# A change to a kernel

A Trainium2 kernel in raw Bass. Each change is traced through the code before it is run; then its result is given, and at the end why.

## The inputs

From the reference program:

~~~python
kernel_name = 'mk_prb_d4_jaxref_r8_e63c30'
~~~

The reference program's inputs, by name, type and shape:

~~~text
L0_attn_x: float32 [4, 1024, 128]
L0_attn_W: float32 [128, 128]
L0_attn_bias: float32 [128]
L0_ffn_W_r: float32 [128, 128]
L0_ffn_W_k: float32 [128, 128]
L0_ffn_W_v: float32 [128, 128]
L0_ffn_mu_r: float32 [128]
L0_ffn_mu_k: float32 [128]
L1_attn_qkv: float32 [128, 3, 16, 64]
L1_attn_out_w: float32 [16, 64, 128]
L1_attn_rpe_bias: float32 [16, 256]
L1_ffn_gate_w: float32 [128, 8]
L1_ffn_gate_b: float32 [8]
L1_ffn_w1: float32 [8, 128, 512]
L1_ffn_b1: float32 [8, 512]
L1_ffn_w2: float32 [8, 512, 128]
L1_ffn_b2: float32 [8, 128]
L1_ffn_ln_g: float32 [128]
L1_ffn_ln_b: float32 [128]
L2_attn_Wq: float32 [128, 128]
L2_attn_Wk: float32 [128, 128]
L2_attn_Wv: float32 [128, 128]
L2_attn_Wo: float32 [128, 128]
L2_ffn_router_w: float32 [128, 8]
L2_ffn_router_b: float32 [8]
L2_ffn_w1: float32 [8, 128, 512]
L2_ffn_b1: float32 [8, 512]
L2_ffn_w2: float32 [8, 512, 128]
L2_ffn_b2: float32 [8, 128]
L2_ffn_ow1: float32 [128, 512]
L2_ffn_ob1: float32 [512]
L2_ffn_ow2: float32 [512, 128]
L2_ffn_ob2: float32 [128]
L3_attn_conv_w: float32 [128, 1, 3]
L3_attn_maa_x: float32 [128]
L3_attn_maa_w: float32 [128]
L3_attn_maa_k: float32 [128]
L3_attn_maa_v: float32 [128]
L3_attn_maa_r: float32 [128]
L3_attn_maa_g: float32 [128]
L3_attn_maa_w1: float32 [128, 160]
L3_attn_maa_w2: float32 [5, 32, 128]
L3_attn_time_decay: float32 [128]
L3_attn_decay_w1: float32 [128, 64]
L3_attn_decay_w2: float32 [64, 128]
L3_attn_Wr: float32 [128, 128]
L3_attn_Wk: float32 [128, 128]
L3_attn_Wv: float32 [128, 128]
L3_attn_Wg: float32 [128, 128]
L3_attn_Wo: float32 [128, 128]
L3_attn_ln_w: float32 [128]
L3_attn_ln_b: float32 [128]
L3_attn_gate_w: float32 [128, 128]
L3_attn_gate_b: float32 [128]
L3_ffn_W_r: float32 [128, 128]
L3_ffn_W_k: float32 [128, 128]
L3_ffn_W_v: float32 [128, 128]
L3_ffn_mu_r: float32 [128]
L3_ffn_mu_k: float32 [128]
~~~

## The kernel

This version passes the check below. Parts that the changes do not touch are left out, as marked.

~~~python
import concourse.bass as bass
from concourse import mybir
from contextlib import ExitStack
import numpy as np
F32 = mybir.dt.float32
BF16 = mybir.dt.bfloat16
U32 = mybir.dt.uint32
I32 = mybir.dt.int32
ALU = mybir.AluOpType
ACT = mybir.ActivationFunctionType
AX = mybir.AxisListType
P = 128
B, T = 4, 1024
N = B * T
NT = N // P
TT = T // P
CH = 512
CT = CH // P
# ... lines 19 to 23 left out
    def sb(self, name, shape, dt=F32):
        return self.ctx.enter_context(self.nc.sbuf_tensor(f"{self.tag}_{name}", shape, dt))
    def ps(self, name, shape=(P, CH), dt=F32):
        return self.ctx.enter_context(self.nc.psum_tensor(f"{self.tag}_{name}", list(shape), dt))
    def sem(self, name):
        s = self.nc.alloc_semaphore(f"{self.tag}_{name}")
        self.sems.append(s)
        return s
# ... lines 32 to 35 left out
def load_columns(sp, sem, dst, src, lo=0, hi=None):
    hi = hi or src.shape[1]
# ... lines 38 to 42 left out
    ph = Phase(nc, "init")
# ... lines 44 to 66 left out
def layernorm(nc, G, tag, loads=None):
    ph = Phase(nc, tag)
    X, XNT = G["X"], G["XNT"]
    stats = ph.sb("stats", [P, NT, 6])
    mean = ph.sb("mean", [P, NT])
    half = ph.sb("half", [P, NT])
# ... lines 73 to 77 left out
    XR = G["XR"]
# ... lines 79 to 130 left out
def channel_mix(nc, G, tag, wr, wk, wv, mu_r, mu_k, attn=None):
    ph = Phase(nc, tag)
    X, XNT = G["X"], G["XNT"]
# ... lines 134 to 148 left out
        ph.sem(n) for n in names)
    with nc.Block() as block:
        @block.vector
        def _(dve):
# ... lines 153 to 157 left out
            with dve.Fori(0, B) as b:
# ... lines 159 to 177 left out
                for h in range(2):
                    c = b * 2 + h
                    dve.wait_ge(tr_done, c + 1)
                    xv = X[:, bass.ds(b * TT + h * CT, CT), :]
# ... lines 182 to 194 left out
        def _(pe):
# ... lines 196 to 199 left out
            pe.sem_inc(x_done, 2)
            with pe.Fori(0, B) as b:
# ... lines 202 to 210 left out
                for h in range(2):
                    c = b * 2 + h
                    pe.wait_ge(k2_done, c + 1)
                    pe.matmul(psr[h][:, :], wv, k2[:, h, :], start=True, stop=True).then_inc(v_done, 1)
# ... lines 215 to 221 left out
def tables(nc, G, rpe, slopes, tab1, qstack, ktail):
    ph = Phase(nc, "tab")
    K = P - 1
# ... lines 225 to 232 left out
    made, scanned, filled, cut, stored = (ph.sem(n) for n in ("made", "scanned", "filled", "cut", "stored"))
    with nc.Block() as block:
        @block.gpsimd
        def _(pool):
# ... lines 237 to 241 left out
            pool.memset(t1[:, 0:K], -30000.0).then_inc(made, 1)
        @block.vector
        def _(dve):
            dve.wait_ge(made, 1)
            dve.tensor_tensor_scan(t1[:, K:K + S], rpe, zero[:, 0:S], 0.0, ALU.add, ALU.add).then_inc(scanned, 1)
            dve.tensor_scalar(t2[:, :], dist[:, :], slopes, None, ALU.mult).then_inc(cut, 1)
            dve.wait_ge(scanned, 1)
            dve.tensor_scalar(t1[:, K + S:K + T], zero[:, S:T], t1[:, K + S - 1:K + S], None,
                              ALU.add).then_inc(filled, 1)
            dve.wait_ge(cut, 1)
            dve.tensor_copy(tail[:, 3, :], t2[:, :]).then_inc(cut, 1)
            dve.wait_ge(cut, 2)
            dve.tensor_tensor(rest[:, :], t2[:, :], tail[:, 3, :], ALU.subtract).then_inc(cut, 1)
            dve.wait_ge(cut, 3)
            dve.tensor_copy(tail[:, 4, :], rest[:, :]).then_inc(cut, 1)
            dve.wait_ge(cut, 4)
            dve.tensor_tensor(tail[:, 5, :], rest[:, :], tail[:, 4, :], ALU.subtract).then_inc(filled, 1)
        @block.sync
        def _(sp):
            sp.wait_ge(filled, 2)
            sp.dma_start(tab1, t1[:, :]).then_inc(stored, 16)
            for b in range(B):
                sp.dma_start(qstack[b * H:(b + 1) * H, 72:78, :], qtail[:, :, :]).then_inc(stored, 16)
                sp.dma_start(ktail[b * H:(b + 1) * H, :, :], tail[:, :, :]).then_inc(stored, 16)
            sp.wait_ge(stored, 16 * (1 + 2 * B))
# ... lines 267 to 295 stand in the diff
    rsum, rinv = ph.sb("rsum", [P, U]), ph.sb("rinv", [P, U])
    pS = [ph.ps(f"S{i}") for i in range(NB)]
# ... lines 298 to 458 stand in the diff
                for t in range(CT):
# ... lines 460 to 526 stand in the diff
        def _(act):
            def project_v(p, s, half):
# ... lines 529 to 656 stand in the diff
    ph.end()
def alibi_split(nc, G, wq, wk, wv, V9, qstack, kparts, scale):
    ph = Phase(nc, "a2s")
    XNT = G["XNT"]
    QF, KF, RQ, RK, vT = (ph.sb(n, [P, T]) for n in ("QF", "KF", "RQ", "RK", "vT"))
    parts = ph.sb("parts", [P, 2, 3, T], BF16)
    pQ, pK, pV, pW = (ph.ps(n, (P, T)) for n in ("Q", "K", "V", "W"))
    q_ps, k_ps, v_ps, f_sb, k_sb, v_sb, w_ps, w_sb = (
        ph.sem(n) for n in ("qps", "kps", "vps", "fsb", "ksb", "vsb", "wps", "wsb"))
    high, rest, stored, ones_set, passed = (ph.sem(n) for n in ("high", "rest", "stored", "onesset", "passed"))
    HU = V9.shape[2]
    STORES = 16 * 12
    QR, KR = qstack.shape[1], kparts.shape[1]
    with nc.Block() as block:
        @block.tensor
        def _(pe):
            with pe.Fori(0, B) as b:
                for ps, w, done in ((pQ, wq, q_ps), (pK, wk, k_ps), (pV, wv, v_ps)):
                    if ps is pQ:
                        pe.wait_ge(rest, b * 6 + 6)
                    for half in range(2):
                        ins = pe.matmul(ps[:, half * CH:(half + 1) * CH], w,
                                        XNT[:, b, 1 + half * CH:1 + (half + 1) * CH], start=True, stop=True)
                    ins.then_inc(done, 1)
                pe.wait_ge(v_sb, b + 1)
                pe.wait_ge(w_sb, b + 1)
                for j in range(TT):
# ... lines 684 to 686 left out
        def _(act):
            with act.Fori(0, B) as b:
                act.wait_ge(q_ps, b + 1)
                act.activation(QF[:, :], pQ[:, :], ACT.Copy, scale=scale).then_inc(f_sb, 1)
                act.wait_ge(k_ps, b + 1)
                act.copy(KF[:, :], pK[:, :]).then_inc(f_sb, 1)
                act.wait_ge(stored, (b + 1) * STORES)
                act.wait_ge(f_sb, b * 2 + 1)
                act.copy(parts[:, 0, 0, :], QF[:, :]).then_inc(high, 1)
                act.wait_ge(f_sb, b * 2 + 2)
                act.copy(parts[:, 1, 0, :], KF[:, :]).then_inc(high, 1)
                act.wait_ge(v_ps, b + 1)
                act.copy(vT[:, :], pV[:, :]).then_inc(v_sb, 1)
        @block.vector
        def _(dve):
            dve.sem_inc(rest, 6)
            dve.sem_inc(w_sb, 1)
            with dve.Fori(0, B) as b:
                for s, F, R in ((0, QF, RQ), (1, KF, RK)):
                    dve.wait_ge(high, b * 2 + s + 1)
                    dve.tensor_tensor(R[:, :], F[:, :], parts[:, s, 0, :], ALU.subtract).then_inc(rest, 1)
                    dve.wait_ge(rest, b * 6 + s * 3 + 7)
                    dve.tensor_copy(parts[:, s, 1, :], R[:, :]).then_inc(rest, 1)
                    dve.wait_ge(rest, b * 6 + s * 3 + 8)
                    dve.tensor_tensor(parts[:, s, 2, :], R[:, :], parts[:, s, 1, :], ALU.subtract).then_inc(rest, 1)
                dve.wait_ge(w_ps, b + 1)
                for h in range(2):
                    for g in range(4):
                        src = pW[:, h * CH:(h + 1) * CH].rearrange("p (t g u d) -> p g u t d", t=CT, g=4, u=HU)
# ... lines 716 to 723 left out
        def _(sp):
            sp.sem_inc(stored, STORES)
            with sp.Fori(0, B) as b:
                for a in range(3):
                    if a == 0:
                        sp.wait_ge(high, b * 2 + 1)
                    else:
                        sp.wait_ge(rest, b * 6 + 7 + a)
                    for c in range(3):
                        dst = bass.AP(qstack.tensor, (b * 16 * QR + a * 24 + c * 8) * T, [[QR * T, 16], [T, 8], [1, T]])
                        sp.dma_start(dst, parts[:, 0, a, :]).then_inc(stored, 16)
# ... lines 735 to 743 left out
def alibi_attention(nc, G, V9, qstack, kparts, ktail):
    ph = Phase(nc, "a2")
    HU = V9.shape[2]
    IT = V9.shape[1]
    MR = 72
    mix = G["XR"][:, :, :].rearrange("p a b -> p (a b)").rearrange("p (i t c) -> p i t c", i=IT, t=TT)
    QS = [ph.sb(f"QS{u}", [P, T], BF16) for u in range(HU)]
    KS = [ph.sb(f"KS{u}", [P, T], BF16) for u in range(HU)]
    identb, maskq, maskk = (ph.sb(n, [P, P], BF16) for n in ("identb", "maskq", "maskk"))
    Vg = ph.sb("Vg", [P, HU, TT, 32])
    NP = 4
    PT = ph.sb("PT", [P, NP, CH])
# ... lines 756 to 759 left out
    rinv = ph.sb("rinv", [P, 2, CT, HU])
    pS = [ph.ps(f"S{i}") for i in range(2)]
    pE = [ph.ps(f"E{i}") for i in range(2)]
    pO = [ph.ps(f"O{i}") for i in range(2)]
# ... lines 764 to 766 left out
    U = len(sunits)
    HELD = 3
    zeroed, consts = ph.sem("zeroed"), ph.sem("consts")
# ... lines 770 to 772 left out
    s_ps, s_max, m_all, m_ps, m_sb, m_part, m_row = (
        ph.sem(n) for n in ("sps", "smax", "mall", "mps", "msb", "mpart", "mrow"))
    e_ps, e_sb, weighed, v_sb = (ph.sem(n) for n in ("eps", "esb", "weighed", "vsb"))
    passed, passed_pe = ph.sem("passed"), ph.sem("passedpe")
    o_sb, t_ps, r_inv, t_used = (ph.sem(n) for n in ("osb", "tps", "rinvs", "tused"))
    def loops(eng, body):
        with eng.Fori(0, IT - 1) as it:
            body(it, False)
        body(IT - 1, True)
    with nc.Block() as block:
        @block.gpsimd
        def _(pool):
# ... lines 785 to 788 left out
            pool.tensor_copy(identb[:, :], G["ident"][:, :]).then_inc(consts, 1)
# ... lines 790 to 796 left out
            def values(it, u):
                pool.tensor_copy(Vg[:, u, :, 0:9], V9[:, bass.ds(it, 1), u, :, :]
                                 .rearrange("p o t d -> p (o t) d")).then_inc(v_sb, 1)
            def split(h, s):
                pool.wait_ge(m_sb, h + 1)
                pool.sem_inc(passed, 1)
                pool.tensor_copy(mrow[:, s, 0, :], minus[:, :]).then_inc(m_part, 1)
                pool.wait_ge(m_part, h * 3 + 1)
                pool.tensor_tensor(res[:, :], minus[:, :], mrow[:, s, 0, :], ALU.subtract).then_inc(m_part, 1)
                pool.wait_ge(m_part, h * 3 + 2)
                pool.sem_inc(passed, 1)
                pool.tensor_copy(mrow[:, s, 1, :], res[:, :]).then_inc(m_part, 1)
                pool.wait_ge(m_part, h * 3 + 3)
                pool.tensor_tensor(mrow[:, s, 2, :], res[:, :], mrow[:, s, 1, :], ALU.subtract).then_inc(m_row, 1)
# ... lines 811 to 823 left out
        def _(sp):
            def load(it, u):
                h = it * HU + u
                sp.dma_start(QS[u][0:MR + 6, :], bass.AP(qstack.tensor, h * (MR + 6) * T, [[T, MR + 6], [1, T]]))\
                  .then_inc(stack_in[u], 16)
                sp.dma_start(KS[u][0:MR, :], bass.AP(kparts.tensor, h * 24 * T, [[0, 3], [T, 24], [1, T]]))\
                  .then_inc(stack_in[u], 16)
                sp.dma_start(KS[u][MR:MR + 6, :], bass.AP(ktail.tensor, h * 6 * T, [[T, 6], [1, T]]))\
                  .then_inc(stack_in[u], 16)
# ... lines 833 to 937 left out
            def body(it, last):
                for u in range(HU):
                    for n, (c, j) in enumerate(eunits):
                        at = (it * HU + u) * U + n
                        off = max(0, j * P - c * CH)
                        act.wait_ge(e_ps, at + 1)
                        act.wait_ge(weighed, at + 1)
                        act.activation(PT[:, n % NP, off:CH], pE[n % 2][:, off:CH], ACT.Exp).then_inc(e_sb, 1)
                        if n == (1 if u == 0 else 0) and not (last and u == HU - 1):
                            rows(it * HU + u + 1)
# ... lines 948 to 965 left out
            def normalise(it, c):
                v = pX[1 - c][:, :].rearrange("p (t u d) -> p t u d", t=CT, u=HU)
                dve.wait_ge(t_ps, 2 * it + c + 1)
                dve.reciprocal(rinv[:, c, :, :], v[:, :, :, 8]).then_inc(r_inv, 1)
                dve.wait_ge(r_inv, 2 * it + c + 1)
                out = (mix[:, it, c * CT:(c + 1) * CT, :] if isinstance(it, int) else
                       mix[:, bass.ds(it, 1), c * CT:(c + 1) * CT, :].rearrange("p o t c -> p (o t) c"))
                dve.tensor_tensor(out.rearrange("p t (u d) -> p t u d", u=HU), v[:, :, :, 0:8],
                                  rinv[:, c, :, :].unsqueeze(3).to_broadcast([P, CT, HU, 8]), ALU.mult).then_inc(t_used, 1)
            def body(it, last):
                for u in range(HU):
                    h = it * HU + u
                    ahead = not (last and u + 2 >= HU)
                    for k in range(U):
                        if ahead:
                            maximum(h + 2, u % 2, k)
                        if u == HU - 1 and k == 6:
                            empty(it, 0, CT)
                        if u == HU - 1 and k == U - HELD:
                            empty(it, 1, U)
                    if ahead:
                        join(h + 2, u % 2)
                for c in range(2):
                    normalise(it, c)
# ... lines 990 to 996 left out
    ph = Phase(nc, "a2o")
    X = G["X"]
    mix = G["XR"][:, :, :].rearrange("p a b -> p (a b)").rearrange("p (i t c) -> p i t c", i=4 * B, t=TT)
    rows = ph.sb("rows", [P, 2, CT, 4, 32])
    mT = ph.sb("mT", [P, 2, CH])
    pT = [ph.ps(f"T{i}") for i in range(2)]
    pY = [ph.ps(f"Y{i}") for i in range(2)]
    r_sb, t_ps, t_sb, y_ps, y_sb = (ph.sem(n) for n in ("rsb", "tps", "tsb", "yps", "ysb"))
    chunks = NT // CT
# ... lines 1006 to 1008 left out
            def turn(c):
                if c >= 2:
                    pe.wait_ge(t_sb, c - 1)
                pe.wait_ge(r_sb, c + 1)
                for j in range(CT):
                    ins = pe.transpose(pT[c % 2][:, j * P:(j + 1) * P],
                                       rows[:, c % 2, j, :, :].rearrange("p g d -> p (g d)"), G["ident"][:, :])
                ins.then_inc(t_ps, 1)
# ... lines 1017 to 1051 left out
    ph = Phase(nc, tag)
    X, XNT = G["X"], G["XNT"]
# ... lines 1054 to 1067 left out
    on = ph.sb("on", [P, CT, P])
    pU = [ph.ps(f"U{i}") for i in range(3)]
    pY = [ph.ps(f"Y{i}") for i in range(2)]
    pR = ph.ps("R")
# ... lines 1072 to 1218 left out
    ph = Phase(nc, tag)
    X, XNT, XR = G["X"], G["XNT"], G["XR"]
# ... lines 1221 to 1229 left out
        ph.sb(n, [P, NT]) for n in ("eid", "rank", "valid", "inval", "spare", "slot", "scf", "gaf", "tmp"))
# ... lines 1231 to 1243 left out
    const, zeroed, scattered, loaded, stored, ob_in = (
        ph.sem(n) for n in ("const", "zeroed", "scattered", "loaded", "stored", "obin"))
# ... lines 1246 to 1248 left out
        ph.sem(n) for n in ("slots", "btps", "btsb", "up", "actup", "down", "actdown", "ytps", "ytsb", "valid"))
# ... lines 1250 to 1432 left out
def wkv(nc, G, tag, w):
    ph = Phase(nc, tag)
    X, XNT = G["X"], G["XNT"]
    HK = 8
    GN_EPS = 1e-5 * 64
    dx, x5, t5a, xa, xb = (ph.sb(n, [P, T]) for n in ("dx", "x5", "t5a", "xa", "xb"))
# ... lines 1439 to 1442 left out
    Sb = ph.sb("Sb", [P, 2, T + 1])
# ... lines 1444 to 1451 left out
    def loops(eng, body):
        with eng.Fori(0, B - 1) as b:
            body(b, False)
        body(B - 1, True)
# ... lines 1456 to 1459 left out
    with nc.Block() as block:
# ... lines 1461 to 1561 left out
        def _(act):
# ... lines 1563 to 1569 left out
            def body(b, last):
# ... lines 1571 to 1594 left out
        def _(dve):
# ... lines 1596 to 1610 left out
            def body(b, last):
# ... lines 1612 to 1657 left out
                step("g2", dve.tensor_scalar(xb[:, :], xa[:, :], w["ln_w"], w["ln_b"], ALU.mult, ALU.add))
                step("gn", dve.tensor_tensor(xa[:, :], xb[:, :], g[:, :], ALU.mult))
                dve.wait_ge(S("o_ps"), b + 1)
                xv = X[:, bass.ds(b * TT, TT), :]
# ... lines 1662 to 1665 left out
    ph = Phase(nc, "fin")
# ... lines 1667 to 1673 left out
def pack(inputs):
    a = {k: np.asarray(v) for k, v in inputs.items()}
    cols, at = [[], [], []], {}
# ... lines 1677 to 1680 left out
        at[name] = (part, sum(c.shape[1] for c in cols[part]), m.shape[1])
# ... lines 1682 to 1715 left out
    w2 = a["L3_attn_maa_w2"]
# ... lines 1717 to 1725 left out
    rows = np.stack([a["L1_ffn_ln_g"], a["L1_ffn_ln_b"], a["L2_ffn_ob2"]])
    return [np.ascontiguousarray(np.concatenate(c, 1)) for c in cols] + [np.ascontiguousarray(rows)], at
def build(nc, x, wts, rows, out, at, stages="0f1g23h"):
    with ExitStack() as ctx:
        def sb(name, shape, dt=F32):
            return ctx.enter_context(nc.sbuf_tensor(name, shape, dt))
        G = dict(X=sb("X", [P, NT, P]), XNT=sb("XNT", [P, B, TP]), XR=sb("XR", [P, NT, P]),
                 WA=sb("WA", [P, max(wts[0].shape[1], wts[2].shape[1])]), ident=sb("ident", [P, P]),
# ... lines 1734 to 1736 left out
        G["WB"] = inner.enter_context(nc.sbuf_tensor("WB", [P, wts[1].shape[1]], F32))
        def w(name, rows=P):
            part, lo, n = at[name]
            return (G["WA"], G["WB"], G["WA"])[part][0:rows, lo:lo + n]
        constants(nc, G, wts, at["rpe"][1])
        if "0" in stages:
            layernorm(nc, G, "n0")
            channel_mix(nc, G, "l0", w("L0W_r"), w("L0W_k"), w("L0W_v"), w("L0mu_r"), w("L0mu_k"), (w("W0"), w("b0")))
        layernorm(nc, G, "n1", lambda sp: sp.wait_ge(G["in1"], G["in1_n"]))
        tab1 = nc.dram_tensor("tab1", [16, P - 1 + T], F32).ap()
        qstack = nc.dram_tensor("qstack", [B * 16, 78, T], BF16).ap()
        ktail = nc.dram_tensor("ktail", [B * 16, 6, T], BF16).ap()
        tables(nc, G, w("rpe", 16), w("slopes", 16), tab1, qstack, ktail)
# ... lines 1750 to 1756 stand in the diff
            ybuf = nc.dram_tensor("slot_out", [8 * 160 + 1, P], F32).ap()
            moe_capacity(nc, G, "f2", w("rw"), w("rb", 8), w("x1"), w("xb1"), w("x2"), w("xb2"), w("ow1"), w("ob1"),
                         w("ow2"), rows, buf, ybuf)
        if "2" in stages:
            kparts = nc.dram_tensor("kparts", [B * 16, 24, T], BF16).ap()
            with nc.sbuf_tensor("V9", [P, 4 * B, 4, TT, 9], F32) as V9:
                alibi_split(nc, G, w("L2q"), w("L2k"), w("L2v"), V9, qstack, kparts, 8 ** -0.5)
                alibi_attention(nc, G, V9, qstack, kparts, ktail)
                alibi_out(nc, G, w("L2o"))
        inner.close()
        in3 = nc.alloc_semaphore("in3")
        layernorm(nc, G, "n3", lambda sp: sp.wait_ge(in3, load_columns(sp, in3, G["WA"], wts[2])))
        if "3" in stages:
            names = ("conv_w maa_x maa_w maa_k maa_v maa_r maa_g time_decay ln_w ln_b gate_b maa_w1 maa_w2 decay_w1 decay_w2 "
                     "Wr Wk Wg Wo gate_w Wv8 mean8 pick").split()
# ... lines 1772 to 1777 left out
def kernel(**inputs):
# ... lines 1779 to 1781 left out
    packed, at = pack(inputs)
# ... lines 1783 to 1789 left out
~~~

## The check

Each version is built for the chip and then run in the instruction-level simulator with its race detector on. The run must end, and the outputs must be finite and agree with the reference within bounds. A version can fail by a data race, a semaphore race, a deadlock, NaN or inf, wrong values, a read of memory that it has not written, or a refusal by the build. The simulator fills memory that was never written with NaN and refuses most reads of bytes that still belong to an earlier tile.

## Change 1, to the kernel above

~~~diff
--- before.py
+++ after.py
@@ -267,29 +267,27 @@
     ph.end()
 def attention(nc, G, wq_all, wk_all, wv_all, wo_all, tab, scale, w1, w2):
     ph = Phase(nc, "a1")
-    X, XNT = G["X"], G["XNT"]
+    X, XNT, XR = G["X"], G["XNT"], G["XR"]
     HG = 2
     D = P // HG
-    NG = wq_all.shape[1] // P
+    NG = 8
     IT = NG * B
     U = HG * TT
     K = P - 1
-    units = [(u, i) for u in range(HG) for i in range(TT)]
-    chunks = [(n, c) for n, (u, i) in enumerate(units) for c in range(i // CT + 1)]
+    chunks = [(i, c, u) for i in range(TT) for c in range(i // CT + 1) for u in range(HG)]
+    turns = [(i, u, c) for i in range(TT) for u in range(HG) for c in range(i // CT + 1)]
     R = len(chunks)
-    last = {n: k for k, (n, c) in enumerate(chunks)}
-    joined = [n for n, (u, i) in enumerate(units) if i >= CT]
+    chunk_at = {key: k for k, key in enumerate(chunks)}
+    turn_at = {key: k for k, key in enumerate(turns)}
+    JOIN = HG * (TT - CT)
+    HALF = R // 2
     NB = 3
     wq, wk, wv, wo = ph.sb("wq", [P, P]), ph.sb("wk", [P, P]), ph.sb("wv", [P, P]), ph.sb("wo", [P, P])
-    tb = ph.sb("tb", [P, HG, T])
-    xb = ph.sb("xb", [P, T])
-    Qf, Kf = ph.sb("Qf", [P, T]), ph.sb("Kf", [P, T])
-    parts = [ph.sb(f"parts{n}", [P, 3, T], BF16) for n in "qk"]
-    QS = [ph.sb(f"QS{s}", [P, HG, 2, T], BF16) for s in range(2)]
-    KS = ph.sb("KS", [P, HG, 3, T], BF16)
-    NPB = 4
-    Pb = G["XR"][:, :, :].rearrange("p (s k) d -> p s (k d)", s=NPB)
-    Sb, PT = w1.rearrange("p (n s t) -> p n s t", n=2, s=2)[:, 0], w1.rearrange("p (n s t) -> p n s t", n=2, s=2)[:, 1]
+    tb = ph.sb("tb", [P, 2, HG, T])
+    Qf, Kf = ph.sb("Qf", [P, 2, T]), ph.sb("Kf", [P, 2, T])
+    PT = ph.sb("PT", [P, 4, T])
+    S_low = w1.rearrange("p (n t) -> p n t", n=4)
+    S_high = XR[:, :, :].rearrange("p (n k) d -> p n (k d)", n=4)
     V = [w2[:, s * T:(s + 1) * T].rearrange("p (j d) -> p j d", j=TT) for s in range(2)]
     mU = [w2[:, (2 + s) * T:(3 + s) * T] for s in range(2)]
     nmax, half_max = ph.sb("nmax", [P, U]), ph.sb("halfmax", [P, 2, U])
@@ -298,161 +296,103 @@
     pT = [ph.ps(f"T{i}") for i in range(2)]
     pO = [ph.ps(f"O{i}") for i in range(2)]
     pP = ph.ps("P")
-    zeroed, w_ok, x_ok, wo_ok, cut, passed = (ph.sem(n) for n in ("zeroed", "wok", "xok", "wook", "cut", "passed"))
-    stack_a, stack_b = ph.sem("stacka"), ph.sem("stackb")
-    LA, LB, LQ = 16 * 14, 16 * 6, 16 * 8
-    tb_in, tb_ok = [ph.sem(f"tbin{u}") for u in range(HG)], [ph.sem(f"tbok{u}") for u in range(HG)]
+    zeroed, w_ok, wv_ok, wo_ok = (ph.sem(n) for n in ("zeroed", "wok", "wvok", "wook"))
+    tb_in = [ph.sem(f"tbin{s}") for s in range(2)]
     q_ps, k_ps, v_ps, q_sb, k_sb, v_sb = (ph.sem(n) for n in ("qps", "kps", "vps", "qsb", "ksb", "vsb"))
-    s_ps, s_sb, m_ok, p_sb, t_ps, t_sb_a, t_sb_d = (
-        ph.sem(n) for n in ("sps", "ssb", "mok", "psb", "tps", "tsba", "tsbd"))
-    pv_ps, o_sb, y_ps, x_sb, r_inv, n_sb = (ph.sem(n) for n in ("pvps", "osb", "yps", "xsb", "rinvs", "nsb"))
-    passed_dve, passed_pe, high = ph.sem("passeddve"), ph.sem("passedpe"), ph.sem("high")
-    on_act = [n % 3 != 1 for n, c in chunks]
-    acts = [k for k in range(R) if on_act[k]]
-    dves = [k for k in range(R) if not on_act[k]]
-    OUT = {6: 0, 7: 1}
-    EARLY = {14: 4}
-    LATE = {0: 0, 1: 1, 2: 2, 3: 3, 15: 5}
-    HIGHS = {3: 0, 5: 1}
-    TAKE = EARLY | {n + 1: j for n, j in LATE.items()}
-    def copied(k):
-        return (t_sb_a, len(acts), acts.index(k) + 1) if on_act[k] else (t_sb_d, len(dves), dves.index(k) + 1)
+    s_ps, s_sb, m_ok, p_sb, r_inv, n_sb = (ph.sem(n) for n in ("sps", "ssb", "mok", "psb", "rinvs", "nsb"))
+    t_ps, t_sb_a, t_sb_d, pv_ps, o_sb, y_ps, x_sb = (
+        ph.sem(n) for n in ("tps", "tsba", "tsbd", "pvps", "osb", "yps", "xsb"))
+    PROJECT = {0: 0, 1: 1, 2: 2, 3: 3, 6: 4}
+    OUT = {4: 0, 5: 1}
     def length(i):
         return (i + 1) * P
-    def span(n, c):
-        return c * CH, min((c + 1) * CH, length(units[n][1]))
-    def place(it, n):
-        return it + n // U, n % U
+    def span(i, c):
+        return c * CH, min((c + 1) * CH, length(i))
+    def soft(i, u):
+        return (S_low, S_high)[i % 4 // 2][:, i % 2 * HG + u, 0:length(i)]
+    def ahead(it, b, i):
+        return it + i // TT, (b + i // TT) % B, i % TT
     def loops(eng, body):
-        with eng.Fori(0, NG) as g:
-            with eng.Fori(0, B // 2) as h:
-                body(g * B + h * 2, 0, 3 - h * 2, h * 2 + 1)
-                body(g * B + h * 2 + 1, 1, h * 2, 2 - h * 2)
+        with eng.Fori(0, NG // 2) as g2:
+            for gp in range(2):
+                for b in range(B):
+                    body(g2, gp, b)
+    def number(g2, gp, b):
+        return g2 * (2 * B) + (gp * B + b)
     with nc.Block() as block:
         @block.sync
         def _(sp):
-            def load(g, u):
-                src = bass.AP(tab.tensor, (g * HG + u) * (K + T), [[1, P], [1, T]])
-                sp.dma_start(tb[:, u, :], src).then_inc(tb_in[u], 16)
-            def stack(p, s, bias):
-                sp.wait_ge(cut, p * 6 + 9)
+            def load(g, s):
                 for u in range(HG):
-                    rows = slice(u * D, (u + 1) * D)
-                    for n, (lo, hi) in enumerate(((0, 1), (0, 2))):
-                        sp.dma_start(QS[s][0:D, u, n, :], parts[0][rows, lo, :]).then_inc(stack_a, 16)
-                        sp.dma_start(QS[s][D:P, u, n, :], parts[0][rows, hi, :]).then_inc(stack_a, 16)
-                sp.wait_ge(cut, p * 6 + 12)
-                for u, done in ((0, stack_a), (1, stack_b)):
-                    sp.wait_ge(s_ps, p * R + R // HG * (u + 1))
-                    rows = slice(u * D, (u + 1) * D)
-                    for n, (lo, hi) in enumerate(((0, 0), (1, 1), (2, 0))):
-                        sp.dma_start(KS[0:D, u, n, :], parts[1][rows, lo, :]).then_inc(done, 16)
-                        sp.dma_start(KS[D:P, u, n, :], parts[1][rows, hi, :]).then_inc(done, 16)
-                    bias(u)
-            def group(g, end):
-                def bias(u):
-                    sp.wait_ge(s_sb, NB + (g * B + B - 1) * R + R // HG * (u + 1))
-                    load(g + 1, u)
-                for b in range(1, B + 1):
-                    stack(g * B + b, b % 2, bias if b == B and not end else lambda u: None)
-                if not end:
-                    for u in range(HG):
-                        sp.wait_ge(tb_in[u], g * 16 + 32)
-                        sp.sem_inc(tb_ok[u], B)
-            for u in range(HG):
-                load(0, u)
-            for u in range(HG):
-                sp.wait_ge(tb_in[u], 16)
-                sp.sem_inc(tb_ok[u], B)
-            stack(0, 0, lambda u: None)
-            with sp.Fori(0, NG - 1) as g:
-                group(g, False)
-            sp.sem_inc(tb_ok[0], B)
-            group(NG - 1, True)
-            sp.wait_ge(stack_a, LA * (IT + 2))
-            sp.wait_ge(stack_b, LB * (IT + 2))
+                    src = bass.AP(tab.tensor, (g * HG + u) * (K + T), [[1, P], [1, T]])
+                    sp.dma_start(tb[:, s, u, :], src).then_inc(tb_in[s], 16)
+            for s in range(2):
+                load(s, s)
+            with sp.Fori(0, NG // 2 - 1) as g2:
+                for gp in range(2):
+                    sp.wait_ge(s_sb, (number(g2, gp, 0) + B) * R + NB)
+                    load(g2 * 2 + (gp + 2), gp)
+            sp.sem_inc(tb_in[0], 32)
+            for s in range(2):
+                sp.wait_ge(tb_in[s], 16 * NG)
         @block.gpsimd
         def _(pool):
-            def weights(g):
-                pool.tensor_copy(wq[:, :], wq_all[:, bass.ds(g * P, P)])
-                pool.tensor_copy(wk[:, :], wk_all[:, bass.ds(g * P, P)]).then_inc(w_ok, B)
-            def sequence(b):
-                pool.tensor_copy(xb[:, :], XNT[:, b, 1:1 + T]).then_inc(x_ok, 1)
-            def split(p, F, n):
-                at = p * 6 + n * 3 + 6
-                pool.wait_ge(high, 2 * p + n + 1)
-                pool.tensor_tensor(F[:, :], F[:, :], parts[n][:, 0, :], ALU.subtract).then_inc(cut, 1)
-                pool.wait_ge(cut, at + 1)
-                pool.sem_inc(passed, 1)
-                pool.tensor_copy(parts[n][:, 1, :], F[:, :]).then_inc(cut, 1)
-                pool.wait_ge(cut, at + 2)
-                pool.tensor_tensor(parts[n][:, 2, :], F[:, :], parts[n][:, 1, :], ALU.subtract).then_inc(cut, 1)
-            def splits(p):
-                split(p, Qf, 0)
-                split(p, Kf, 1)
-            def group(g, end):
-                for b in range(1, B + 1):
-                    p = g * B + b
-                    pool.wait_ge(v_ps, p * 2)
-                    pool.sem_inc(passed, 1)
-                    if b == B and not end:
-                        pool.tensor_copy(wv[:, :], wv_all[:, bass.ds((g + 1) * P, P)])
-                    sequence(b % B)
-                    splits(p)
-                    if b == 1:
-                        pool.wait_ge(y_ps, (g * B + 1) * 2)
-                        pool.sem_inc(passed, 1)
-                        pool.tensor_copy(wo[:, :], wo_all[:, bass.ds(g * P, P)]).then_inc(wo_ok, B)
-                    if b == B - 1 and not end:
-                        weights(g + 1)
+            def normalise(it, i):
+                at, _, i0 = ahead(it, 0, i)
+                pool.wait_ge(r_inv, at * TT + i0 + 1)
+                for u in range(HG):
+                    n = i0 * HG + u
+                    pool.tensor_scalar(soft(i0, u), soft(i0, u), rinv[:, n:n + 1], 1.0, ALU.mult,
+                                       ALU.mult).then_inc(n_sb, 1)
             pool.memset(wo[:, :], 0.0)
             pool.memset(mU[1], 0.0).then_inc(zeroed, 1)
-            pool.wait_ge(zeroed, 1)
-            pool.sem_inc(wo_ok, 1)
-            pool.sem_inc(stack_a, LA)
-            pool.sem_inc(stack_b, LB)
-            pool.sem_inc(cut, 6)
-            weights(0)
-            pool.tensor_copy(wv[:, :], wv_all[:, 0:P])
-            sequence(0)
-            splits(0)
-            with pool.Fori(0, NG - 1) as g:
-                group(g, False)
-            pool.sem_inc(w_ok, B)
-            group(NG - 1, True)
+            pool.tensor_copy(wq[:, :], wq_all[:, 0:P])
+            pool.tensor_copy(wk[:, :], wk_all[:, 0:P]).then_inc(w_ok, 1)
+            pool.tensor_copy(wv[:, :], wv_all[:, 0:P]).then_inc(wv_ok, 1)
+            normalise(0, 0)
+            def body(g2, gp, b):
+                it = number(g2, gp, b)
+                g = g2 * 2 + gp
+                for i in range(TT):
+                    normalise(it, i + 1)
+                    if b == 2 and i == 5:
+                        pool.wait_ge(k_ps, it * 2 + 4)
+                        pool.tensor_copy(wq[:, :], wq_all[:, bass.ds((g + 1) * P, P)])
+                        pool.tensor_copy(wk[:, :], wk_all[:, bass.ds((g + 1) * P, P)]).then_inc(w_ok, 1)
+                    if b == 3 and i == 1:
+                        pool.wait_ge(v_ps, it * 2 + 2)
+                        pool.tensor_copy(wv[:, :], wv_all[:, bass.ds((g + 1) * P, P)]).then_inc(wv_ok, 1)
+                    if b == 0 and i == 6:
+                        pool.wait_ge(y_ps, it * 2 + 2)
+                        pool.tensor_copy(wo[:, :], wo_all[:, bass.ds(g * P, P)]).then_inc(wo_ok, 1)
+            loops(pool, body)
         @block.tensor
         def _(pe):
             def project(p, b, job):
                 kind, half = divmod(job, 2)
                 if kind < 2:
-                    if job == 0:
-                        pe.wait_ge(w_ok, p + 1)
-                        pe.wait_ge(v_sb, 2 * p + 2)
-                    else:
-                        pe.wait_ge(k_sb if job == 3 else q_sb, 2 * p + (1 if half else 2))
-                    pe.sem_inc(passed_pe, 1)
                     pe.matmul(pP[:, :], (wq, wk)[kind][:, :], XNT[:, b, 1 + half * CH:1 + (half + 1) * CH],
                               start=True, stop=True).then_inc((q_ps, k_ps)[kind], 1)
                 else:
-                    if half:
-                        pe.wait_ge(v_sb, 2 * p + 3)
-                    else:
-                        pe.wait_ge(x_ok, p + 1)
-                        if isinstance(p, int) and p == 0:
-                            pe.wait_ge(k_sb, 2)
-                        else:
-                            pe.wait_ge(x_sb, 2 * p)
                     for t in range(CT):
                         i = half * CT + t
-                        ins = pe.matmul(pP[:, t * P:(t + 1) * P], xb[:, i * P:(i + 1) * P], wv[:, :], start=True, stop=True)
+                        ins = pe.matmul(pP[:, t * P:(t + 1) * P], XNT[:, b, 1 + i * P:1 + (i + 1) * P], wv[:, :],
+                                        start=True, stop=True)
                     ins.then_inc(v_ps, 1)
+            def evacuated(it, job):
+                if job == 0:
+                    pe.wait_ge(v_sb, it * 2 + 2)
+                elif job in (1, 2):
+                    pe.wait_ge(q_sb, it * 2 + 2 + job)
+                elif job == 3:
+                    pe.wait_ge(k_sb, it * 2 + 3)
+                elif job == 4:
+                    pe.wait_ge(x_sb, it * 2 + 2)
+                else:
+                    pe.wait_ge(v_sb, it * 2 + 3)
             def output(it, s, j):
                 if j == 0:
-                    if isinstance(it, int) and it == IT:
-                        pe.wait_ge(v_sb, it * 2 + 4)
-                    else:
-                        pe.wait_ge(k_sb, it * 2 + 4)
-                    pe.wait_ge(wo_ok, it + 1)
+                    pe.wait_ge(k_sb, it * 2 + 4)
                     pe.wait_ge(o_sb, it * 2 + 2)
                 else:
                     pe.wait_ge(x_sb, it * 2 + 1)
@@ -460,67 +400,85 @@
                     ins = pe.matmul(pP[:, t * P:(t + 1) * P], mU[1 - s][:, (j * CT + t) * P:(j * CT + t + 1) * P], wo[:, :],
                                     start=True, stop=True)
                 ins.then_inc(y_ps, 1)
-            def scores(it, n, s):
-                at, n0 = place(it, n)
-                s = (s + n // U) % 2
-                u, i = units[n0]
-                if n0 == 0:
-                    pe.wait_ge(stack_a, LA * at + 2 * LA)
-                if n0 == TT:
-                    pe.wait_ge(stack_b, LB * at + 2 * LB)
-                for k, (m, c) in enumerate(chunks):
-                    if m == n0:
-                        lo, hi = span(m, c)
-                        pe.wait_ge(s_sb, at * R + k + 1)
-                        for m3, q in enumerate((0, 0, 1)):
-                            ins = pe.matmul(pS[k % NB][:, 0:hi - lo], QS[s][:, u, q, i * P:(i + 1) * P],
-                                            KS[:, u, m3, lo:hi], start=(m3 == 0), stop=(m3 == 2))
-                        ins.then_inc(s_ps, 1)
-            def transposes(it, n):
-                pe.wait_ge(n_sb, it * U + n + 1)
-                for k, (m, c) in enumerate(chunks):
-                    if m == n:
-                        sem, per, nth = copied((k - 2) % R)
-                        pe.wait_ge(sem, it * per + nth + (per if k >= 2 else 0))
-                        lo, hi = span(n, c)
-                        for j in range(lo // P, hi // P):
-                            ins = pe.transpose(pT[k % 2][:, j * P - lo:(j + 1) * P - lo], Pb[:, n % NPB, j * P:(j + 1) * P],
-                                               G["ident"][:, :])
-                        ins.then_inc(t_ps, 1)
-            def values(it, n, s):
-                u, i = units[n]
-                sem, per, nth = copied(last[n])
-                pe.wait_ge(sem, it * per + nth + per)
-                if n == 0:
-                    pe.wait_ge(v_sb, it * 2 + 4)
-                if n in (0, CT):
-                    pe.wait_ge(o_sb, it * 2 + n // CT + 1)
+            def scores(it, b, i, c):
+                at, b0, i0 = ahead(it, b, i)
+                if (i0, c, 0) not in chunk_at:
+                    return
+                if i0 == 0:
+                    pe.wait_ge(q_sb, at * 2 + 2)
+                    pe.wait_ge(k_sb, at * 2 + 2)
+                lo, hi = span(i0, c)
+                for u in range(HG):
+                    k = chunk_at[i0, c, u]
+                    half = slice(u * D, (u + 1) * D)
+                    pe.wait_ge(s_sb, at * R + k + 1)
+                    pe.matmul(pS[k % NB][:, 0:hi - lo], Qf[half, b0 % 2, i0 * P:(i0 + 1) * P], Kf[half, b0 % 2, lo:hi],
+                              start=True, stop=True).then_inc(s_ps, 1)
+            def turn(it, i, u):
+                pe.wait_ge(n_sb, it * U + i * HG + u + 1)
+                for c in range(i // CT + 1):
+                    k = turn_at[i, u, c]
+                    pe.wait_ge((t_sb_a, t_sb_d)[k % 2], it * HALF + k // 2 + 1)
+                    lo, hi = span(i, c)
+                    for j in range(lo // P, hi // P):
+                        ins = pe.transpose(pT[k % 2][:, j * P - lo:(j + 1) * P - lo], soft(i, u)[:, j * P:(j + 1) * P],
+                                           G["ident"][:, :])
+                    ins.then_inc(t_ps, 1)
+            def values(it, s, i):
+                done = turn_at[i, HG - 1, i // CT] + 1
+                pe.wait_ge(t_sb_a, it * HALF + (done + 1) // 2 + 1)
+                pe.wait_ge(t_sb_d, it * HALF + done // 2 + 1)
+                if i == 0:
+                    pe.wait_ge(v_sb, it * 2 + 2)
+                if i in (0, CT):
+                    pe.wait_ge(o_sb, it * 2 + i // CT + 1)
                 for j in range(i + 1):
-                    ins = pe.matmul(pO[i // CT][u * D:(u + 1) * D, i % CT * P:(i % CT + 1) * P],
-                                    V[s][:, j, u * D:(u + 1) * D], PT[:, n % 2, j * P:(j + 1) * P],
-                                    start=(j == 0), stop=(j == i))
+                    for u in range(HG):
+                        half = slice(u * D, (u + 1) * D)
+                        ins = pe.matmul(pO[i // CT][half, i % CT * P:(i % CT + 1) * P], V[s][:, j, half],
+                                        PT[:, i % 2 * HG + u, j * P:(j + 1) * P], start=(j == 0), stop=(j == i))
                 ins.then_inc(pv_ps, 1)
-            def body(it, s, b_before, b_after):
-                for n in range(U):
-                    scores(it, n + 2, s)
-                    if n in OUT:
-                        output(it, s, OUT[n])
-                    if n in EARLY:
-                        project(it + 1, b_after, EARLY[n])
-                    transposes(it, n)
-                    if n >= 1:
-                        values(it, n - 1, s)
-                    if n in LATE:
-                        project(it + 1, b_after, LATE[n])
-                values(it, U - 1, s)
-            pe.sem_inc(s_ps, R)
-            pe.sem_inc(t_ps, R)
+            def body(g2, gp, b):
+                it = number(g2, gp, b)
+                g = g2 * 2 + gp
+                s = b % 2
+                after = (b + 1) % B
+                for i in range(TT):
+                    scores(it, b, i + 2, 0)
+                    if i in PROJECT:
+                        if b == B - 1 and PROJECT[i] == 0:
+                            pe.wait_ge(w_ok, g + 2)
+                        if b == B - 1 and PROJECT[i] == 4:
+                            pe.wait_ge(wv_ok, g + 2)
+                        evacuated(it, PROJECT[i])
+                        project(it + 1, after, PROJECT[i])
+                    if i in OUT:
+                        if b == 1 and OUT[i] == 0:
+                            pe.wait_ge(wo_ok, g + 1)
+                        output(it, s, OUT[i])
+                    turn(it, i, 0)
+                    scores(it, b, i + 2, 1)
+                    turn(it, i, 1)
+                    if i >= 1:
+                        values(it, s, i - 1)
+                evacuated(it, 5)
+                project(it + 1, after, 5)
+                values(it, s, TT - 1)
             pe.wait_ge(zeroed, 1)
+            pe.wait_ge(w_ok, 1)
+            pe.wait_ge(wv_ok, 1)
             for job in range(6):
+                if job in (1, 2):
+                    pe.wait_ge(q_sb, job)
+                elif job in (3, 4):
+                    pe.wait_ge(k_sb, job - 2)
+                elif job == 5:
+                    pe.wait_ge(v_sb, 1)
                 project(0, 0, job)
-            for n in range(2):
-                scores(0, n, 0)
+            for i in range(2):
+                scores(0, 0, i, 0)
             loops(pe, body)
+            pe.wait_ge(v_sb, IT * 2 + 2)
             for j in range(2):
                 output(IT, 0, j)
         @block.scalar
@@ -529,128 +487,118 @@
                 act.wait_ge(v_ps, 2 * p + half + 1)
                 act.copy(V[s][:, half * CT:(half + 1) * CT, :], pP[:, :].rearrange("p (k d) -> p k d", k=CT))\
                    .then_inc(v_sb, 1)
-            def project_k(p, half):
+            def project_k(p, s, half):
                 act.wait_ge(k_ps, 2 * p + half + 1)
-                act.wait_ge(cut, p * 6 + 6)
-                act.copy(Kf[:, half * CH:(half + 1) * CH], pP[:, :]).then_inc(k_sb, 1)
-            def highs(p, n):
-                act.wait_ge((q_sb, k_sb)[n], 2 * p + 2)
-                act.wait_ge(stack_a, LA * p + LA)
-                if n:
-                    act.wait_ge(stack_b, LB * p + LB)
-                act.copy(parts[n][:, 0, :], (Qf, Kf)[n][:, :]).then_inc(high, 1)
-            def exponentials(it, n):
-                at, n0 = place(it, n)
-                u, i = units[n0]
-                if i < CT:
-                    act.wait_ge(s_sb, NB + at * R + last[n0] + 1)
-                else:
-                    act.wait_ge(m_ok, at * len(joined) + joined.index(n0) + 1)
-                act.wait_ge(t_ps, at * R + last[(n0 - NPB) % U] + 1 + (R if n0 >= NPB else 0))
-                act.activation(Pb[:, n0 % NPB, 0:length(i)], Sb[:, n0 % 2, 0:length(i)], ACT.Exp,
-                               bias=nmax[:, n0:n0 + 1], scale=-1.0, accum_out=rsum[:, n0:n0 + 1]).then_inc(p_sb, 1)
-            def copies(it, n):
-                for k, (m, c) in enumerate(chunks):
-                    if m == n and on_act[k]:
-                        lo, hi = span(n, c)
-                        act.wait_ge(t_ps, it * R + R + k + 1)
-                        act.copy(PT[:, n % 2, lo:hi], pT[k % 2][:, 0:hi - lo]).then_inc(t_sb_a, 1)
+                act.copy(Kf[:, s, half * CH:(half + 1) * CH], pP[:, :]).then_inc(k_sb, 1)
+            def exponentials(it, i):
+                at, _, i0 = ahead(it, 0, i)
+                for u in range(HG):
+                    n = i0 * HG + u
+                    if i0 < CT:
+                        act.wait_ge(s_sb, NB + at * R + chunk_at[i0, 0, u] + 1)
+                    else:
+                        act.wait_ge(m_ok, at * JOIN + (i0 - CT) * HG + u + 1)
+                    act.activation(soft(i0, u), soft(i0, u), ACT.Exp, bias=nmax[:, n:n + 1], scale=-1.0,
+                                   accum_out=rsum[:, n:n + 1]).then_inc(p_sb, 1)
+            def copies(it, i):
+                for u in range(HG):
+                    for c in range(i // CT + 1):
+                        k = turn_at[i, u, c]
+                        if k % 2 == 0:
+                            lo, hi = span(i, c)
+                            act.wait_ge(t_ps, it * R + k + 1)
+                            act.copy(PT[:, i % 2 * HG + u, lo:hi], pT[0][:, 0:hi - lo]).then_inc(t_sb_a, 1)
             def empty(it, s, c):
-                act.wait_ge(pv_ps, it * U + U - CT + CT * c)
+                act.wait_ge(pv_ps, it * TT + CT * (c + 1))
                 act.copy(mU[s][:, c * CH:(c + 1) * CH], pO[c][:, :]).then_inc(o_sb, 1)
-            def body(it, s, b_before, b_after):
-                for n in range(U):
-                    if TAKE.get(n) in (2, 3):
-                        project_k(it + 1, TAKE[n] - 2)
-                    if n in HIGHS:
-                        highs(it + 1, HIGHS[n])
-                    if TAKE.get(n) in (4, 5):
-                        project_v(it + 1, 1 - s, TAKE[n] - 4)
-                    copies(it, n)
-                    exponentials(it, n + 2)
-                    if n == U - CT + 1:
+            def body(g2, gp, b):
+                it = number(g2, gp, b)
+                s = b % 2
+                for i in range(TT):
+                    if PROJECT.get(i) in (2, 3):
+                        project_k(it + 1, 1 - s, PROJECT[i] - 2)
+                    if PROJECT.get(i) == 4:
+                        project_v(it + 1, 1 - s, 0)
+                    copies(it, i)
+                    if i == CT + 1:
                         empty(it, s, 0)
+                    exponentials(it, i + 2)
                 project_v(it + 1, 1 - s, 1)
                 empty(it, s, 1)
-            act.sem_inc(p_sb, 2)
-            act.sem_inc(t_sb_a, len(acts))
+            act.sem_inc(t_sb_a, 1)
             act.sem_inc(o_sb, 2)
-            act.sem_inc(v_sb, 2)
-            act.wait_ge(zeroed, 1)
-            highs(0, 0)
             for half in range(2):
-                project_k(0, half)
-            highs(0, 1)
+                project_k(0, 0, half)
             for half in range(2):
                 project_v(0, 0, half)
-            for n in range(2):
-                exponentials(0, n)
+            for i in range(2):
+                exponentials(0, i)
             loops(act, body)
         @block.vector
         def _(dve):
             def project_q(p, s, half):
                 dve.wait_ge(q_ps, 2 * p + half + 1)
-                dve.wait_ge(cut, p * 6 + 3)
-                dve.tensor_scalar(Qf[:, half * CH:(half + 1) * CH], pP[:, :], scale, None, ALU.mult).then_inc(q_sb, 1)
-            def bias(it, n):
-                at, n0 = place(it, n)
-                u, i = units[n0]
-                L = length(i)
-                for k, (m, c) in enumerate(chunks):
-                    if m != n0:
-                        continue
-                    if i == 0:
-                        dve.wait_ge(tb_ok[u], at + 1)
-                    if c == 0:
-                        dve.wait_ge(p_sb, at * U + n0 + 1)
-                    dve.wait_ge(s_ps, at * R + R + k + 1)
-                    dve.sem_inc(passed_dve, 1)
-                    lo, hi = span(n0, c)
-                    peak = nmax[:, n0:n0 + 1] if i < CT else half_max[:, c, n0:n0 + 1]
-                    first, end = L - 1 - lo, L - hi - 1
-                    dve.tensor_tensor_reduce(out=Sb[:, n0 % 2, lo:hi], in0=pS[k % NB][:, 0:hi - lo],
-                                             in1=tb[:, u, first:(end if end >= 0 else None):-1], scale=-1.0,
+                dve.tensor_scalar(Qf[:, s, half * CH:(half + 1) * CH], pP[:, :], scale, None, ALU.mult).then_inc(q_sb, 1)
+            def bias(g2, gp, b, i, c):
+                it = number(g2, gp, b)
+                at, b0, i0 = ahead(it, b, i)
+                if (i0, c, 0) not in chunk_at:
+                    return
+                table = (gp + (i >= TT and b == B - 1)) % 2
+                if i0 == 0 and b0 == 0:
+                    dve.wait_ge(tb_in[table], g2 * 32 + (64 if gp == 1 and i >= TT else 32))
+                L = length(i0)
+                lo, hi = span(i0, c)
+                first, end = L - 1 - lo, L - hi - 1
+                for u in range(HG):
+                    n, k = i0 * HG + u, chunk_at[i0, c, u]
+                    dve.wait_ge(s_ps, at * R + k + 1)
+                    peak = nmax[:, n:n + 1] if i0 < CT else half_max[:, c, n:n + 1]
+                    dve.tensor_tensor_reduce(out=soft(i0, u)[:, lo:hi], in0=pS[k % NB][:, 0:hi - lo],
+                                             in1=tb[:, table, u, first:(end if end >= 0 else None):-1], scale=-1.0,
                                              scalar=3.0e38, op0=ALU.add, op1=ALU.min, accum_out=peak).then_inc(s_sb, 1)
-                if i >= CT:
-                    dve.wait_ge(s_sb, NB + at * R + last[n0] + 1)
-                    dve.tensor_tensor(nmax[:, n0:n0 + 1], half_max[:, 0, n0:n0 + 1], half_max[:, 1, n0:n0 + 1],
-                                      ALU.min).then_inc(m_ok, 1)
-            def copies(it, n):
-                for k, (m, c) in enumerate(chunks):
-                    if m == n and not on_act[k]:
-                        lo, hi = span(n, c)
-                        dve.wait_ge(t_ps, it * R + R + k + 1)
-                        dve.tensor_copy(PT[:, n % 2, lo:hi], pT[k % 2][:, 0:hi - lo]).then_inc(t_sb_d, 1)
-            def normalise(it, n):
-                at, n0 = place(it, n)
-                x = Pb[:, n0 % NPB, 0:length(units[n0][1])]
-                dve.wait_ge(p_sb, at * U + n0 + 3)
-                dve.reciprocal(rinv[:, n0:n0 + 1], rsum[:, n0:n0 + 1]).then_inc(r_inv, 1)
-                dve.wait_ge(r_inv, at * U + n0 + 1)
-                dve.tensor_scalar(x, x, rinv[:, n0:n0 + 1], None, ALU.mult).then_inc(n_sb, 1)
+                if c == 1:
+                    dve.wait_ge(s_sb, NB + at * R + chunk_at[i0, 1, HG - 1] + 1)
+                    for u in range(HG):
+                        n = i0 * HG + u
+                        dve.tensor_tensor(nmax[:, n:n + 1], half_max[:, 0, n:n + 1], half_max[:, 1, n:n + 1],
+                                          ALU.min).then_inc(m_ok, 1)
+            def copies(it, i):
+                for u in range(HG):
+                    for c in range(i // CT + 1):
+                        k = turn_at[i, u, c]
+                        if k % 2:
+                            lo, hi = span(i, c)
+                            dve.wait_ge(t_ps, it * R + k + 1)
+                            dve.tensor_copy(PT[:, i % 2 * HG + u, lo:hi], pT[1][:, 0:hi - lo]).then_inc(t_sb_d, 1)
+            def inverse(it, i):
+                at, _, i0 = ahead(it, 0, i)
+                dve.wait_ge(p_sb, at * U + i0 * HG + HG)
+                dve.reciprocal(rinv[:, i0 * HG:i0 * HG + HG], rsum[:, i0 * HG:i0 * HG + HG]).then_inc(r_inv, 1)
             def add(it, b, j):
                 dve.wait_ge(y_ps, it * 2 + j + 1)
-                dve.sem_inc(passed_dve, 1)
                 i = b * TT + j * CT
-                xv = X[:, i:i + CT, :] if isinstance(b, int) else X[:, bass.ds(i, CT), :]
+                xv = X[:, i:i + CT, :]
                 dve.tensor_tensor(xv, xv, pP[:, :].rearrange("p (k d) -> p k d", k=CT), ALU.add).then_inc(x_sb, 1)
-            def body(it, s, b_before, b_after):
-                for n in range(U):
-                    if n in OUT:
-                        add(it, b_before, OUT[n])
-                    if TAKE.get(n) in (0, 1):
-                        project_q(it + 1, 1 - s, TAKE[n])
-                    bias(it, n + 2)
-                    normalise(it, n + 1)
-                    copies(it, n)
+            def body(g2, gp, b):
+                it = number(g2, gp, b)
+                s = b % 2
+                for i in range(TT):
+                    inverse(it, i + 1)
+                    bias(g2, gp, b, i + 2, 0)
+                    if i in OUT:
+                        add(it, (b - 1) % B, OUT[i])
+                    if PROJECT.get(i) in (0, 1):
+                        project_q(it + 1, 1 - s, PROJECT[i])
+                    copies(it, i)
+                    bias(g2, gp, b, i + 2, 1)
             dve.sem_inc(s_sb, NB)
-            dve.sem_inc(t_sb_d, len(dves))
-            dve.wait_ge(zeroed, 1)
+            dve.sem_inc(t_sb_d, 1)
             for half in range(2):
                 project_q(0, 0, half)
-            for n in range(2):
-                bias(0, n)
-            normalise(0, 0)
+            for i in range(2):
+                bias(0, 0, 0, i, 0)
+            inverse(0, 0)
             loops(dve, body)
             for j in range(2):
                 add(IT, B - 1, j)
@@ -1750,7 +1698,8 @@
         if "f" in stages:
             moe_top2(nc, G, "f1", w("gw1"), w("gb1", 8), w("w1"), w("b1"), w("w2"), w("b2", 8), rows)
         if "1" in stages:
-            attention(nc, G, w("L1q"), w("L1k"), w("L1v"), w("L1o"), tab1, 64 ** -0.5, w("w1"), w("w2"))
+            q, k, v, o = (G["WA"][:, at[n][1]:at[n][1] + 1152] for n in ("L1q", "L1k", "L1v", "L1o"))
+            attention(nc, G, q, k, v, o, tab1, 64 ** -0.5, w("w1"), w("w2"))
         layernorm(nc, G, "n2", lambda sp: sp.wait_ge(G["in2"], G["in2_n"]))
         if "g" in stages:
             buf = nc.dram_tensor("slots", [8 * 160 + N, P], F32).ap()
~~~

### Trace

**Step 1. Hunks in order.**
- Hunk 1, setup: NG is fixed at 8. `chunks` is reordered to (i, c, u) and `turns` is added. `tb`, `Qf`, `Kf` gain a second slot and `PT` has four. The scores live in `S_low` (w1) and `S_high` (XR). `parts`, `QS`, `KS`, `xb` go.
- Hunk 2, semaphores: `cut`, `stack_a/b`, `tb_ok`, `x_ok`, `high` go and `wv_ok` is added. The loops become 4 x 2 x 4.
- SP: table loads straight into `tb[:, s]`, then a `sem_inc(tb_in[0], 32)`.
- Pool: weight copies, and `normalise` in place.
- PE: fp32 `scores`, then `turn`, `values`, `project`, `evacuated`, `output`, and the epilogue.
- ACT: evacuation of K and V, `exponentials`, even `copies`, `empty`.
- DVE: evacuation of Q, `bias`, odd `copies`, `inverse`, `add`.
- build: four 1152-column slices of `G["WA"]`.

**Step 2. Counts.** R = 4·1·2 + 4·2·2 = 24, HALF = 12, JOIN = 8, U = 16, IT = 32. The body runs 4·2·4 = 32 times, with `number` from 0 to 31. R is a multiple of NB = 3 and of 2, so the bank phases repeat from trip to trip.

**Step 3. Weight slices.** Is column block 8 legal? Pool copies `bass.ds((g + 1) * P, P)` at g = 7, which is columns 1024 to 1151. This is why the slices are 1152 wide. The product is projected for p = 32 and its scores are not emitted as output. The packing order in WA is left out, so its neighbours cannot be named.

**Step 4. Score banks.** `pe.wait_ge(s_sb, at * R + k + 1)` with a pre-increment of 3 means chunk k-3 has been read. For k = 3 it needs 4, so chunk 0 is done. For k = 23 it needs 24, so chunk 20 is done. DVE takes chunks in the same order: `bias(..., 0)` runs u = 0, 1, then `bias(..., 1)`. The second chunk of c = 1 needs only the first of c = 0, which DVE takes before `copies`. No cycle arises here.

**Step 5. Score slots.** Does `soft(i+2)` overwrite a row still being transposed? Slots repeat after four i. DVE writes the slot after `s_ps` of scores(i+2), and PE issued those matmuls after both `turn(i-2)`. The Trainium skill's TensorE page says that matmuls start and complete in program order, so that read is over.

**Step 6. Transpose banks and PT.** Turn k waits for `it * HALF + k // 2 + 1` with a pre-increment of 1, so k = 2 needs 2, meaning copy 0 is done. At it = 1, k = 0 needs 13, all 12 copies plus the seed. PT slot `i % 2 * HG + u` was last read by `values(i-2)`, ahead of `turn(i)` on PE. `values` waits on both copy semaphores with the even and odd counts.

**Step 7. Bank pP, body.** Jobs follow one another as follows.
- Job 0 needs v_sb 2it+2, the second V half of p = it.
- Job 1 needs q_sb 2it+3, and job 2 needs q_sb 2it+4.
- Job 3 needs k_sb 2it+3, the first K half of p = it+1.
- `output(it, s, 0)` at i = 4 needs k_sb 2it+4, the second K half of p = it+1, issued at i = 3.
- Output 1 needs x_sb 2it+1, job 4 needs x_sb 2it+2, and job 5 needs v_sb 2it+3.

At it = 0 these are 2, 3, 4, 3, 4, 1, 2, 3. All of them arrive. At it = 31 the K wait is 66, and p = 32 brings k_sb to 66.

**Step 8. Weight reloads.** Pool waits for k_ps 2it+4 at b = 2, the last K matmul of the old group, and PE waits for `w_ok` g+2 at b = 3. `wv` waits for v_ps 2it+2 at b = 3. `wo` waits for y_ps 2it+2 at b = 0, and PE waits for wo_ok g+1 at b = 1. Each reload sits between its last old reader and its first new one.

**Step 9. Tables.** SP reloads slot gp after s_sb reaches `(number + B) * R + NB`, when every read of that group is done. The DVE wait at g2 = 3 wrapping out of gp = 1 is 96 + 64 = 160, supplied by four pairs of DMAs (128) plus the 32.

Is that increment ordered? SP issues load(6, 0), then, a group later, load(7, 1) and `sp.sem_inc(tb_in[0], 32)`, with no wait on `tb_in[0]` between. DVE's wait for 128 before group 6 could in principle be met by 96 + 32 while load(6, 0) is in flight. The removed code kept such seeds on `tb_ok`. This is a real weakness, although load(6, 0) was issued one group, four sequences, earlier.

**Step 10. Outputs.** `empty(it, s, 0)` waits for pv_ps 8it+4, issued by PE at i = 4, and ACT asks after `copies(5)`. `values` at i = 0 and 4 waits for o_sb 2it+1 and 2it+2 over a seed of 2. The zeroed `mU[1]` and `wo` make the first output add 0.

**Step 11. Epilogue.** After the loops PE runs `pe.wait_ge(v_sb, IT * 2 + 2)`, which asks for 66. v_sb has 2 from the prologue and 64 from the body, so that passes. Then `output(IT, 0, 0)` runs, and its first line is unconditional: `pe.wait_ge(k_sb, it * 2 + 4)`, or 2·32 + 4 = 68.

Who raises k_sb? Only `project_k`, once per half: 2 in the prologue for p = 0, and 2 in each of 32 trips for p = 1 to 32. That totals 66. No seed exists: ACT's `sem_inc` calls are for `t_sb_a` and `o_sb`. The removed version branched here with `it == IT` to a v_sb wait; the new text adds a v_sb wait before the call but leaves the K wait inside. The projection that would bring 67 and 68 is p = 33, which is never issued.

**Step 12. Consequence.** PE stops before the last y_ps pair. DVE's `add(IT, B - 1, 0)` waits for y_ps 65, which stays at 64. Nothing else can release either engine, and the Block never ends.

**Step 13. Weighing.** The epilogue wait is two short on every schedule, so a hang is certain if the run gets there. The `tb_in[0]` seed of step 9 lies earlier in time, and a strict detector might report it as a semaphore race first. Its bad interleaving needs a DMA that lasts a whole group. The forecast is a deadlock on `k_sb` in the final output.

Verdict before the run: it deadlocks (chance of passing: 3 in 100).

### Result

The version failed with a semaphore race.

~~~text
SemaphoreRace: DVE (I-13770) waits for semaphore $106 a1_tbin0 >= 128, which can be met by SP (I-1788) (incremented it to 112), SP (I-1795) (incremented it to 128) and also by SP (I-1821) (incremented it to 160): on hardware the wait may pass after either.
~~~

## Trying a fix

Step 9 found this: SP's seed, I-1821, can stand in for load(6, 0), whose DMAs I-1788 and I-1795 reach 112 and 128. The seed must follow both completions. Step 11's missing k_sb 67 and 68 needs mending too: that wait belongs only in the body.

~~~diff
--- before.py
+++ after.py
@@ -333,7 +333,7 @@
                     sp.wait_ge(s_sb, (number(g2, gp, 0) + B) * R + NB)
                     load(g2 * 2 + (gp + 2), gp)
-            sp.sem_inc(tb_in[0], 32)
             for s in range(2):
                 sp.wait_ge(tb_in[s], 16 * NG)
+            sp.sem_inc(tb_in[0], 32)
         @block.gpsimd
         def _(pool):
@@ -393,5 +393,4 @@
             def output(it, s, j):
                 if j == 0:
-                    pe.wait_ge(k_sb, it * 2 + 4)
                     pe.wait_ge(o_sb, it * 2 + 2)
                 else:
@@ -454,4 +453,6 @@
                         project(it + 1, after, PROJECT[i])
                     if i in OUT:
+                        if OUT[i] == 0:
+                            pe.wait_ge(k_sb, it * 2 + 4)
                         if b == 1 and OUT[i] == 0:
                             pe.wait_ge(wo_ok, g + 1)
~~~

The seed now follows the 128 that DVE's wait counts, and the last wait for 160 is still met. The final output keeps its v_sb wait for 66, which covers the last evacuation of pP, and the body keeps its k_sb waits. No count changes. The remaining risk is a second fault behind the race; the recount of banks and slots finds none. Chance of passing: 82 in 100.

The patched version passed the check.

The run confirms both mends together: the seed behind both waits, and the `k_sb` wait moved to `body`. It tested neither alone, and the patched version was not run on a chip. The patch cures both faults and gives up no overlap between loads and scores. The seed now also follows `tb_in[1]` at 128, but DVE has needed that table since it = 27. No other printed place needs the mend.

## Why change 1 failed

The rule that decides is a settled one: an increment that a wait does not count is safe when it is ordered after the wait or after the increments that it counts. Here `s_sb` at (20 + 4)·24 + 3 = 579 releases SP just as DVE comes to its wait, so neither holds. Before the change, `tb_ok` took the seed, and SP alone raised it.

The second fault has a rule of count: a wait may ask for no more than its producers raise.

A chip is exposed too. The Trainium skill's DMA page says that only the full completion count shows landed data. A stale table would need `load(6, 0)` to stay in flight for about four sequences, which is unlikely (not run).

The trace in hindsight. Step 9 found the right pair and the right sum. Step 13 went wrong, because it weighed the race by how plausible the bad interleaving is: "Its bad interleaving needs a DMA that lasts a whole group".

The detector's message rests on missing order, not on duration, so the report was as certain as the hang. It also falls at trip 23, before the epilogue.

The hang of step 11 holds by count, but the first run stopped before it, and no run showed it. In the patched version the epilogue relies on `pe.wait_ge(v_sb, IT * 2 + 2)`, which 2 + 64 = 66 meets.

To carry over. When an increment is added to a semaphore that something else also raises, take each wait that does not count it but that it could help to meet. The increment must be ordered after that wait, or after the increments that the wait counts. If for any such wait it is ordered after neither, rank the race as certain under a race detector, and place it by the earliest wait of that kind.
